# Transformer layer: self-attention, causal cross-attention, routed expert feed-forward, eight batches

A Trainium2 kernel in raw Bass, and a series of changes to it. Each change is traced through the code, then its result is given.

Each engine follows a hand-ordered event list inside `Fori(0, B)`, and explicit semaphores alone connect the lists. Per batch, the tensor engine forms projections in the two banks of `G` and scores in the two slots of `S`, while the scalar and vector engines evacuate, exponentiate, divide and normalize. Sync spreads the first attention's queries and keys through DRAM into `q_slots` and `k1st`, and Pool prepares constants, the reciprocal deviations and the token table. The vector engine's `search` keeps the largest keys in `found` by rounds of `max` and `match_replace` counted on `pick`. After the batch loop, gathered tokens pass through the experts in turns of `EU`, and Pool adds the results into `sums`.

## The inputs

The reference program's inputs, by name, type and shape:

~~~text
x: float32 [8, 512, 256]
ctx_1024: float32 [8, 512, 256]
L0_attn_Wq: float32 [256, 256]
L0_attn_bq: float32 [256]
L0_attn_Wk: float32 [256, 64]
L0_attn_bk: float32 [64]
L0_attn_Wv: float32 [256, 64]
L0_attn_bv: float32 [64]
L0_attn_Wo: float32 [256, 256]
L0_attn_bo: float32 [256]
L0_xattn_W_Q: float32 [16, 256, 64]
L0_xattn_W_K: float32 [16, 256, 64]
L0_xattn_W_V: float32 [16, 256, 64]
L0_xattn_W_O: float32 [16, 64, 256]
L0_xattn_b_Q: float32 [16, 64]
L0_xattn_b_K: float32 [16, 64]
L0_xattn_b_V: float32 [16, 64]
L0_xattn_b_O: float32 [256]
L0_ffn_gate_w: float32 [256, 64]
L0_ffn_shared_gate_w: float32 [256, 1]
L0_ffn_shared_gate_up_w: float32 [256, 1024]
L0_ffn_shared_down_w: float32 [512, 256]
L0_ffn_expert_gate_up_w: float32 [64, 256, 256]
L0_ffn_expert_down_w: float32 [64, 128, 256]
~~~

## The kernel

This version passes the check below. Parts that the changes do not touch are left out, as marked.

~~~python
from contextlib import ExitStack
import concourse.bass as bass
from concourse import mybir
F32 = mybir.dt.float32
F32R = mybir.dt.float32r
BF16 = mybir.dt.bfloat16
U32 = mybir.dt.uint32
ALU = mybir.AluOpType
ACT = mybir.ActivationFunctionType
AX_X = mybir.AxisListType.X
P = 128
B, SEQ, D = 8, 512, 256
TOK = B * SEQ
NT = SEQ // P
DC = D // P
H = 16
UNITS = H // 2
HD1, KV1 = 16, 4
HD2 = 64
STEPS = UNITS * NT
E, TOPK, CAP = 64, 8, 128
FS = 512
FI = 128
ROW = D + E
NROW = TOK + CAP
EPS = 1e-5
MASKED = -1e30
YS = 2
EU = 8
EARLY = 4
AHEAD = 12
PU = 4
TURNS = E // EU
FB = 4
def self_attention_timeline():
# ... lines 36 to 43 left out
    for x, (g, i) in enumerate(pairs):
# ... lines 45 to 47 left out
                later.append((x + 2, ("NT", pairs[x + AHEAD][0])))
        order.append(("X", (g, i)))
        for due in [d for d in later if d[0] <= x]:
            order.append(due[1])
            later.remove(due)
        if i % 2 == 1:
            later.append((x + 1, ("PV1", (g, i // 2))))
        if i == 2 * NT - 1:
            later += [(x + 2, ("E1", g)), (x + 3, ("SM", g)), (x + 5, ("RS", g))]
    order += [("PV1", (KV1 - 1, NT - 1)), ("E1", KV1 - 1), ("V2", 4), ("SM", KV1 - 1), ("V2", 5), ("RS", KV1 - 1)]
    return order
CROSS = {"tensor": ("SKT", "SQT", "STV", "ST"),
         "scalar": ("TSK", "TSQ", "TSV", "TS"),
         "vector": ("SRTKp", "SRTQ", "SRTp", "SRT")}
def cross_attention_timeline(engine):
# ... lines 63 to 81 left out
def head_timeline():
    return ([("xT", c) for c in range(DC)] + [("q1", c) for c in range(DC)] + [("k1", 0), ("v1", 0)] +
            [("cT", c) for c in range(DC)])
# ... lines 85 to 96 left out
USES = {"xT": ["xT"], "q1": ["q1"], "k1": ["k1"], "v1": ["v1"], "cT": ["cT"], "V2": ["V2"], "NT": ["nt"],
# ... lines 98 to 100 left out
def build(nc, x, ctx, Wq1, bq1, Wk1, bk1, Wv1, bv1, Wo1, bo1, WQ, WK, WV, WO, bQ, bK, bV, bO,
# ... lines 102 to 113 left out
    NG = len(g_index)
# ... lines 115 to 119 left out
    NS = len(s_index)
    HI_PARTS = ("q1", "k1", "K2", "Q2")
# ... lines 122 to 124 left out
    with ExitStack() as stack:
        def sb(name, shape, dt=F32):
            return stack.enter_context(nc.sbuf_tensor(name, shape, dt))
        def psum(name, shape, dt=F32):
            return stack.enter_context(nc.psum_tensor(name, shape, dt))
        def sem(name):
            return stack.enter_context(nc.semaphore(name))
        q_parts = nc.dram_tensor("q_parts", (2, H * HD1, SEQ), F32).ap()
        k_parts = nc.dram_tensor("k_parts", (2, KV1 * HD1, SEQ), F32).ap()
        table = nc.dram_tensor("token_table", (NROW, ROW), F32).ap()
        sums = [nc.dram_tensor(f"sum_{i}", (NROW, D), F32).ap() for i in range(YS)]
        S = psum("S", [P, 2, 2, 512])
        T = psum("T", [P, 2, 512])
        G = psum("G", [P, 2, 512])
# ... lines 139 to 165 left out
        cs = sb("cs", [P, NT, D])
        xT = sb("xT", [P, DC, SEQ])
        cT = sb("cT", [P, DC, SEQ])
        x1s = sb("x1s", [P, NT, D])
        x2s = sb("x2s", [P, NT, ROW])
        parts = sb("parts", [P, 2, 2, SEQ], F32R)
        q1st = sb("q1st", [P, 4, SEQ], F32R)
        k1st = sb("k1st", [P, KV1, SEQ], F32R)
        k2z = sb("k2z", [P, 2, 2, 2, SEQ], F32R)
        q_slots = [q1st[:, :, :], parts[:, :, :, :].rearrange("p a b n -> p (a b) n"),
                   k2z[:, 0, :, :, :].rearrange("p a b n -> p (a b) n")]
        KQ = 4 * HD1 + 1
        v1s = sb("v1s", [P, NT, KV1, 32])
        v2s = sb("v2s", [P, NT, H * HD2])
        k1parts = v2s[0:KV1 * HD1, 0, :].rearrange("p (s n) -> p s n", s=2).bitcast(F32R)
        negmax1 = sb("negmax1", [P, 2, 4, NT])
        negrow = sb("negrow", [4 * NT, P], F32R)
        rsum1 = sb("rsum1", [P, 4 * NT])
        probs = sb("probs", [P, 3, 2, SEQ])
        rwide = probs[:, 0, 0, :]
        pT = sb("pT", [P, 2, 2, NT, SEQ])
        p1 = pT[:, :, :, :, :].rearrange("p a b k n -> p (a b k) n").rearrange("p (k h) n -> p k h n", k=NT)
        zT = sb("zT", [P, UNITS, SEQ])
        stats = sb("stats", [P, NT, 6])
        mv = sb("mv", [P, NT, 2])
# ... lines 191 to 301 left out
        FIRST = None
        def g_uses(b, use, n):
            return g_first[use, n] + 1 if b is FIRST else G0 + b * NG + g_index[use, n] + 1
        def g_done_count(b, k):
            return 1 + k // 2 + 1 if b is FIRST else 1 + (G0 // 2) + b * (NG // 2) + k // 2 + 1
        def g_written(eng, b, use, n):
            eng.wait_ge(g_ready, g_uses(b, use, n))
        def head_no(b):
            return 0 if b is FIRST else b + 1
        def g_landed(eng, b, use, n):
            g = (g_first if b is FIRST else g_index)[use, n]
            eng.wait_ge(g_done[g % 2], g_done_count(b, g))
        def g_bank(use, n):
            return G[:, g_index[use, n] % 2, :]
        def g_sem(use, n):
            return g_done[g_index[use, n] % 2]
        def s_written(eng, b, kind, n, bank=1):
            eng.wait_ge(s_ready, 2 * (b * NS + s_index[kind, n]) + bank + 1)
        def s_landed(eng, b, *steps):
            need = {}
            for step in steps:
                k = s_index[step]
                need[k % 2] = max(need.get(k % 2, 0), k // 2 + 1)
            for k, count in sorted(need.items()):
                eng.wait_ge(s_done[k][1], 1 + b * (NS // 2) + count)
        def s_slot(kind, n):
            return S[:, s_index[kind, n] % 2, :, :]
        def s_sem(kind, n, bank):
            return s_done[s_index[kind, n] % 2][bank]
        def alone(eng):
            eng.sem_inc(passed, 1)
        def out_of(s):
            return [T, G][s % PU // 2][:, s % 2, :]
        CONSTS = 14
        W_CROSS = 13
        ROUND_STEPS = 2 * CAP // 8
        def step_no(b, n):
            return b * STEPS + n
        def turn(eng, copy, b, n):
            u, qt = n // NT, n % NT
            nk = qt + 1
            eng.wait_ge(t_ready, step_no(b, n) + 1)
            if u >= 2:
                g_written(eng, b, "PV2", u - 2)
            copy(pT[:, u % 2, :, 0:nk, qt * P:(qt + 1) * P],
                 T[:, :, 0:nk * P].rearrange("p j (k n) -> p j k n", k=nk)).then_inc(pt_ready, 1)
        block = stack.enter_context(nc.Block())
        @block.sync
        def _(sp):
# ... lines 351 to 359 left out
            def load_inputs(batch):
                sp.dma_start(xs[:], x[batch].rearrange("o (t p) d -> p (o t) d", p=P)).then_inc(x_in, 16)
                sp.dma_start(cs[:], ctx[batch].rearrange("o (t p) d -> p (o t) d", p=P)).then_inc(c_in, 16)
            def load_group(g):
                dst = q_slots[g % 3]
                for blk, part in enumerate((0, 1, 0, 1)):
                    sp.dma_start(dst[blk * HD1:(blk + 1) * HD1, :, :].bitcast(F32),
                                 q_parts[part, 4 * g * HD1:4 * (g + 1) * HD1, :].rearrange("(h d) n -> d h n", d=HD1)
                                 ).then_inc(q1_in[g % 3], 16)
                sp.dma_start(dst[KQ - 1:KQ, :, :].bitcast(F32), zero_row[:, :, :]).then_inc(q1_in[g % 3], 16)
            def spread_parts(b):
                for c in range(DC):
                    g_landed(sp, b, "q1", c)
                    for part in range(2):
                        sp.dma_start(q_parts[part, c * P:(c + 1) * P, :], parts[:, c, part, :].bitcast(F32)).then_inc(parts_out, 16)
                g_landed(sp, b, "k1", 0)
                sp.dma_start(k_parts.rearrange("s r n -> r s n"), k1parts.bitcast(F32)).then_inc(kparts_out, 16)
                sp.wait_ge(kparts_out, 16 * (head_no(b) + 1))
                for blk, part in enumerate((0, 0, 1, 1)):
                    sp.dma_start(k1st[blk * HD1:(blk + 1) * HD1, :, :].bitcast(F32),
                                 k_parts[part].rearrange("(h d) n -> d h n", d=HD1)).then_inc(k1_in, 16)
                sp.wait_ge(parts_out, 1 + 64 * (head_no(b) + 1))
                for g in range(3):
# ... lines 383 to 387 left out
            def place_maxima(b, g):
                g_landed(sp, b, "nt", g)
                sp.dma_start(q_slots[g % 3][KQ - 1:KQ, :, :].bitcast(F32),
                             negrow[:].bitcast(F32)).then_inc(nm_in[g % 3], 16)
            load_inputs(slice(0, 1))
            sp.wait_ge(consts, CONSTS)
            sp.wait_ge(ones_done, 4)
            spread_parts(FIRST)
            with sp.Fori(0, B) as b:
# ... lines 397 to 406 left out
            def weights(r, first_turn=False):
                for s in range(EU):
                    n = r * EU + s
                    if not first_turn:
                        sp.wait_ge(e_down, n + 1 - EU)
                    sp.dma_start(wup[:, s, :, :], eup_w[bass.ds(n, 1)].rearrange("o (c p) n -> p (o c) n", p=P)).then_inc(we_in[s], 16)
                    sp.dma_start(wdn[:, s, :], edown_w[bass.ds(n, 1)].rearrange("o p n -> p (o n)")).then_inc(we_in[s], 16)
            sp.wait_ge(k1_in, 64 * (B + 1))
            for g in range(3):
                sp.wait_ge(q1_in[g], 80 * (2 * B + 1 if g == 0 else B + 1))
            g_landed(sp, B - 1, "down", 1)
            sp.wait_ge(batch_out, 1 + B)
# ... lines 419 to 423 left out
            def load_sums(k, part):
                rows = bass.ds((FB * k + part) * SEQ, SEQ)
                for dst, src in ((fin, sums[0]), (fin1, sums[1])):
                    sp.dma_start(dst[part], src[rows, :].rearrange("(t p) n -> p t n", p=P)).then_inc(f_in[part], 16)
            for part in range(FB):
                load_sums(0, part)
            def store_pair(k):
                for part in range(FB):
                    sp.wait_ge(ln_done, NT * (2 * B + FB * k + part + 1))
                    sp.dma_start(out[bass.ds(FB * k + part, 1)].rearrange("o (t p) d -> p (o t) d", p=P), fin[part]).then_inc(f_out[part], 16)
            with sp.Fori(0, B // FB - 1) as k:
                store_pair(k)
                for part in range(FB):
                    sp.wait_ge(f_out[part], 16 * (k + 1))
                    load_sums(k + 1, part)
            store_pair(B // FB - 1)
            for part in range(FB):
                sp.wait_ge(f_out[part], 16 * (B // FB))
        start_at_1 = [base1, *g_done, *s_done[0], *s_done[1], pt_ready, parts_out, batch_out, keyv_done, keys_in, kept, pick]
        @block.gpsimd
        def _(pool):
            for counted in start_at_1:
                pool.sem_inc(counted, 1)
            nc.gpsimd.memset(ident[:], 0.0).then_inc(id_zero, 1)
            pool.wait_ge(id_zero, 1)
            nc.gpsimd.affine_select(out=ident[:], in_=ident[:], compare_op=ALU.not_equal, fill=1.0, base=0,
                                    pattern=[[-1, P]], channel_multiplier=1).then_inc(id_done, 1)
            nc.gpsimd.memset(wo1[:], 0.0).then_inc(id_zero, 1)
            nc.gpsimd.memset(v1s[:], 0.0).then_inc(id_zero, 1)
            pool.wait_ge(id_zero, 3)
            nc.gpsimd.memset(v1s[:, :, :, HD1:HD1 + 1], 1.0).then_inc(v1_done, 1)
            pool.wait_ge(w_head, 16 * 7)
            nc.gpsimd.tensor_scalar(wq1[:], wq1[:], HD1 ** -0.5, None, ALU.mult).then_inc(wprep, 1)
            nc.gpsimd.tensor_scalar(bq1c[:], bq1c[:], HD1 ** -0.5, None, ALU.mult).then_inc(wprep, 1)
            nc.gpsimd.memset(zero[:], 0.0).then_inc(consts, 1)
            nc.gpsimd.memset(k2z[:].bitcast(F32), 0.0).then_inc(consts, 1)
            nc.gpsimd.memset(maskb[:], 0.0).then_inc(consts, 1)
            nc.gpsimd.memset(minus_half[:], -0.5).then_inc(consts, 1)
            nc.gpsimd.memset(sum_rows[:], 0.0).then_inc(consts, 1)
            nc.gpsimd.memset(keys[:], 0.0).then_inc(consts, 1)
            nc.gpsimd.memset(found[:], 0.0).then_inc(consts, 1)
            nc.gpsimd.memset(turned[:], 0.0).then_inc(consts, 1)
            pool.wait_ge(consts, 8)
            nc.gpsimd.affine_select(out=sum_rows[:], in_=sum_rows[:], compare_op=ALU.not_equal, fill=1.0, base=-HD1,
                                    pattern=[[-32, 4]], channel_multiplier=1).then_inc(consts, 1)
            nc.gpsimd.affine_select(out=turned[:], in_=turned[:], compare_op=ALU.not_equal, fill=1.0, base=1 - P,
                                    pattern=[[1, P]], channel_multiplier=1).then_inc(consts, 1)
            nc.gpsimd.iota(token_key[:], pattern=[[-P, NT]], base=TOK, channel_multiplier=-1,
                           allow_small_or_imprecise_dtypes=True).then_inc(consts, 1)
            nc.gpsimd.iota(slot_no[:], pattern=[[0, 1]], base=0, channel_multiplier=1,
                           allow_small_or_imprecise_dtypes=True).then_inc(consts, 1)
            nc.gpsimd.affine_select(out=maskb[:], in_=maskb[:], compare_op=ALU.is_ge, fill=MASKED, base=0,
                                    pattern=[[-1, P]], channel_multiplier=1).then_inc(consts, 1)
            pool.wait_ge(id_done, 1)
            nc.gpsimd.tensor_copy(identb[:], ident[:]).then_inc(consts, 1)
            def residual1(b):
                pool.wait_ge(x_in, 16 * (head_no(b) + 1))
                if b is not FIRST:
                    g_written(pool, b, "x1T", 1)
                nc.gpsimd.tensor_tensor(x1s[:], xs[:], bo1r[:].rearrange("p (o n) -> p o n", o=1).to_broadcast([P, NT, D]),
                                        ALU.add).then_inc(base1, 1)
            residual1(FIRST)
            pool.wait_ge(w_cross, 16 * W_CROSS)
            nc.gpsimd.tensor_scalar(bqc[:], bqc[:], HD2 ** -0.5, None, ALU.mult).then_inc(wprep, 1)
            nc.gpsimd.tensor_scalar(wq2[:], wq2[:], HD2 ** -0.5, None, ALU.mult).then_inc(wprep, 1)
            for i in range(4):
                pool.dma_start(sums[1][i * 1024:(i + 1) * 1024, :].rearrange("(a p) n -> p a n", p=P),
# ... lines 491 to 494 left out
            def inverse_deviation(k):
                pool.wait_ge(ag_done, NT * (k + 1))
                alone(pool)
                nc.gpsimd.tensor_scalar(varps[:], mv[:, :, 1], EPS, None, ALU.add).then_inc(ve_done, 1)
                pool.wait_ge(ve_done, k + 1)
                nc.gpsimd.tensor_tensor(rstd[:], varps[:], minus_half[:], ALU.pow).then_inc(rs_done, 1)
            with pool.Fori(0, B) as b:
                for kind, n in order:
# ... lines 503 to 512 left out
                    elif kind == "keys":
                        pool.wait_ge(keyv_done, 1 + b + 1)
                        pool.dma_start(table[bass.ds(b * SEQ, SEQ), :].rearrange("(t p) n -> p t n", p=P), x2s[:]).then_inc(table_out, 16)
                    elif kind == "down" and n == 1:
                        pool.wait_ge(y0_done, 2 * (b + 1))
                        pool.dma_start(sums[0][bass.ds(b * SEQ, SEQ), :].rearrange("(t p) n -> p t n", p=P), y0s).then_inc(y0_out, 16)
                        for stored in (table_out, y0_out):
                            pool.wait_ge(stored, 16 * (b + 1))
                        pool.sem_inc(batch_out, 1)
            pool.wait_ge(zero_out, 16 * 7)
            def gather(s):
                alone(pool)
                pool.indirect_dma_start(out=xg[:, s, :], out_offset=None, in_=table,
                                        in_offset=bass.IndirectOffsetOnAxis(ap=idx_gather[:, s:s + 1], axis=0)).then_inc(xg_in[s], 16)
            def add_and_gather(r, first_turn=False, last_turn=False):
                for s in range(EU):
                    pool.wait_ge(e_yo, r * EU + s + 1)
                    if s >= YS:
                        pool.wait_ge(y_add[s - YS], 16 * (r + 1))
                    elif not first_turn:
                        pool.wait_ge(y_add[s - YS], 16 * r)
                    alone(pool)
                    pool.indirect_dma_start(out=sums[s % YS], out_offset=bass.IndirectOffsetOnAxis(ap=idx_add[:, s:s + 1], axis=0),
                                            in_=yo[:, s % PU, :], in_offset=None, compute_op=ALU.add).then_inc(y_add[s], 16)
                    if not last_turn:
                        gather(s)
            pool.wait_ge(idx0_done, 1)
            pool.wait_ge(kparts_out, 16 * (B + 1))
            for s in range(EU):
                gather(s)
            add_and_gather(0, first_turn=True)
            with pool.Fori(1, TURNS - 1) as r:
                add_and_gather(r)
            add_and_gather(TURNS - 1, last_turn=True)
# ... lines 547 to 549 left out
        def _(pe):
            pe.wait_ge(id_done, 1)
            pe.wait_ge(wprep, 2)
            def bank(b, use, n, *results):
                index = g_first if b is FIRST else g_index
                g = index[use, n]
                need = {g % 2: g - 2}
                for r in results:
                    need[index[r] % 2] = max(need.get(index[r] % 2, -2), index[r])
                for parity, k in sorted(need.items()):
                    if b is not FIRST or k >= 0:
                        pe.wait_ge(g_done[parity], g_done_count(b, k))
                return G[:, g % 2, :]
            def transposed(b, use, c, src):
                dst = bank(b, use, c)
                for t in range(NT):
                    i = nc.tensor.transpose(dst[:, t * P:(t + 1) * P], src[:, t, c * P:(c + 1) * P], ident[:])
                i.then_inc(g_ready, 1)
            def product(dst, lhs, rhs):
                n = len(lhs)
                for i, (a, m) in enumerate(zip(lhs, rhs)):
                    last = nc.tensor.matmul(dst, a, m, start=(i == 0), stop=(i == n - 1))
                return last
            def scores(b, kind, n, bank):
                k = s_index[kind, n]
                pe.wait_ge(s_done[k % 2][bank], 1 + b * (NS // 2) + k // 2)
                return S[:, k % 2, bank, :]
            def head_part(b, kind, n):
                if kind == "xT":
                    pe.wait_ge(x_in, 16 * (head_no(b) + 1))
                    transposed(b, "xT", n, xs)
                elif kind == "cT":
                    pe.wait_ge(c_in, 16 * (head_no(b) + 1))
                    transposed(b, "cT", n, cs)
                elif kind == "q1":
                    product(bank(b, "q1", n, ("xT", 0), ("xT", 1)), [wq1[:, c, n * P:(n + 1) * P] for c in range(DC)],
                            [xT[:, c, :] for c in range(DC)]).then_inc(g_ready, 1)
                elif kind == "k1":
                    product(bank(b, "k1", 0)[0:KV1 * HD1, :], [wk1[:, c, :] for c in range(DC)],
                            [xT[:, c, :] for c in range(DC)]).then_inc(g_ready, 1)
                elif kind == "v1":
                    dst = bank(b, "v1", 0)
                    for t in range(NT):
                        i = product(dst[:, t * 64:(t + 1) * 64], [xT[:, c, t * P:(t + 1) * P] for c in range(DC)],
                                    [wv1[:, c, :] for c in range(DC)])
                    i.then_inc(g_ready, 1)
            for kind, n in head:
                head_part(FIRST, kind, n)
            for c in range(DC):
                g_landed(pe, FIRST, "cT", c)
            pe.wait_ge(consts, CONSTS)
            pe.wait_ge(ones_done, 4)
            with pe.Fori(0, B) as b:
                for kind, n in order:
                    if (kind, n) in head:
                        head_part(b, kind, n)
                    elif kind == "V2":
                        t, half = n // 2, n % 2
                        pe.wait_ge(w_values, 16 * DC) if n == 0 else None
                        product(bank(b, "V2", n), [cT[:, c, t * P:(t + 1) * P] for c in range(DC)],
                                [wv2[:, c, half * 512:(half + 1) * 512] for c in range(DC)]).then_inc(g_ready, 1)
                    elif kind == "M":
                        g, i = n
                        if n == (0, 0):
                            pe.wait_ge(k1_in, 64 * (b + 1))
                        if i == 0:
                            pe.wait_ge(q1_in[g % 3], 80 * (b * (2 if g % 3 == 0 else 1) + g // 3 + 1))
                        for j in range(2):
                            nc.tensor.matmul(scores(b, "M", n, j), q_slots[g % 3][:, 2 * (i % 2) + j, (i // 2) * P:(i // 2 + 1) * P],
                                             k1st[:, g, :], start=True, stop=True).then_inc(s_ready, 1)
                    elif kind == "NT":
                        s_landed(pe, b, ("M", (n, 2 * NT - 1)))
                        dst = bank(b, "nt", n)
                        alone(pe)
                        nc.tensor.transpose(dst[0:4 * NT, 0:P], negmax1[:, n % 2, :, :].rearrange("p h t -> p (h t)"), ident[:]).then_inc(g_ready, 1)
                    elif kind == "X":
                        g, i = n
                        if i == 0:
                            pe.wait_ge(nm_in[g % 3], 16 * (b * (2 if g % 3 == 0 else 1) + g // 3 + 1))
                        for j in range(2):
                            nc.tensor.matmul(scores(b, "X", n, j), k1st[:, g, (i // 2) * P:(i // 2 + 1) * P],
                                             q_slots[g % 3][:, 2 * (i % 2) + j, :], start=True, stop=True).then_inc(s_ready, 1)
                    elif kind == "PV1":
                        g, kt = n
                        s_landed(pe, b, ("X", (g, 2 * kt)), ("X", (g, 2 * kt + 1)))
                        if kt == 0 and g >= 2:
                            pe.wait_ge(z_copied, b * KV1 + g - 1)
                        for h in range(4):
                            at = nc.tensor.matmul(T[32 * h:32 * h + 32, g % 2, :], v1s[:, kt, g, :], p1[:, kt, h, :],
# ... lines 639 to 641 left out
                    elif kind == "SM":
                        pe.wait_ge(z_copied, b * KV1 + n + 1)
                        dst = bank(b, "sm", n)
                        for t in range(NT):
# ... lines 646 to 651 left out
                                                  rwide[:, t * P:(t + 1) * P],
                                                  ident[:], start=True, stop=True)
                        at.then_inc(g_ready, 1)
                    elif kind in ("o1", "o2"):
                        w, chunks = (wo1, KV1) if kind == "o1" else (wo2, UNITS)
                        if kind == "o1":
                            pe.wait_ge(w_cross, 16 * W_CROSS) if n == 0 else None
                            pe.wait_ge(z_divided, KV1 * (b + 1))
                            dst = bank(b, "o1", n)
                        else:
                            dst = bank(b, "o2", n, *(("PV2", u) for u in range(UNITS)))
                        for t in range(2):
                            tt = 2 * n + t
                            i = product(dst[:, t * D:(t + 1) * D], [zT[:, u, tt * P:(tt + 1) * P] for u in range(chunks)],
                                        [w[:, u, :] for u in range(chunks)])
                        i.then_inc(g_ready, 1)
                    elif kind == "x1T":
                        pe.wait_ge(ln_done, (2 * b + 1) * NT)
                        transposed(b, "x1T", n, x1s)
                    elif kind == "Q2":
                        pe.wait_ge(wprep, 4) if n == 0 else None
                        product(bank(b, "q2", n, ("x1T", 0), ("x1T", 1)), [wq2[:, c, n * P:(n + 1) * P] for c in range(DC)],
                                [xT[:, c, :] for c in range(DC)]).then_inc(g_ready, 1)
                    elif kind == "K2":
                        pe.wait_ge(w_cross, 16 * W_CROSS) if n == 0 else None
                        product(bank(b, "k2", n), [wk2[:, c, n * P:(n + 1) * P] for c in range(DC)],
                                [cT[:, c, :] for c in range(DC)]).then_inc(g_ready, 1)
                    elif kind == "S2":
                        u, qt = n // NT, n % NT
                        w = (qt + 1) * P
                        if qt == 0:
# ... lines 683 to 686 left out
                        for j in range(2):
# ... lines 688 to 693 left out
                            nc.tensor.matmul(bank2[:, qt * P:w], identb[:], maskb[:], start=False, stop=False,
                                             skip_group_check=True)
                            nc.tensor.matmul(dst, hi, k2z[:, j, u % 2, 1, 0:w], start=False, stop=True).then_inc(s_ready, 1)
                    elif kind == "T2":
                        pe.wait_ge(pn_ready, step_no(b, n) + 1)
                        pe.wait_ge(pt_ready, 1 + step_no(b, n))
                        for j in range(2):
                            for kt in range(n % NT + 1):
                                i = nc.tensor.transpose(T[:, j, kt * P:(kt + 1) * P], probs[:, n % 3, j, kt * P:(kt + 1) * P], ident[:])
                        i.then_inc(t_ready, 1)
                    elif kind == "PV2":
                        pe.wait_ge(pt_ready, 1 + step_no(b, NT * n + NT))
                        dst = bank(b, "PV2", n, *(("V2", i) for i in range(2 * NT)))
                        for kt in range(NT):
                            for j in range(2):
# ... lines 709 to 736 left out
                        dst = bank(b, "down", n)
                        for t in range(2):
                            tt = 2 * n + t
                            i = product(dst[:, t * D:(t + 1) * D], [hid[:, f, tt * P:(tt + 1) * P] for f in range(FS // P)],
                                        [sdownw[:, f, :] for f in range(FS // P)])
                        i.then_inc(g_ready, 1)
            pe.wait_ge(pick, 1 + B * ROUND_STEPS + 2 * (CAP // 8 - EARLY))
            nc.tensor.transpose(T[:, 0, 0:P], found[:], ident[:]).then_inc(firstT, 1)
            pe.wait_ge(found_copied, 1)
            nc.tensor.matmul(T[:, 1, 0:E], turned[:], found_rows[:, E:2 * E], start=True, stop=True).then_inc(found_turned, 1)
            def bank_of(s):
                return S[:, s % PU // 2, s % 2, :]
            def tokens(r, s, first_turn):
                if s >= PU or not first_turn:
                    pe.wait_ge(e_act, r * EU + s + 1 - PU)
                pe.wait_ge(xg_in[s], 16 * (r + 1))
                for c in range(DC):
                    i = nc.tensor.transpose(bank_of(s)[:, c * P:(c + 1) * P], xg[:, s, c * P:(c + 1) * P], ident[:])
                i.then_inc(e_tr, 1)
            def up(r, s):
                pe.wait_ge(e_trs, r * EU + s + 1)
                pe.wait_ge(we_in[s % EU], 32 * (r + 1 if s >= 0 else r))
                for half in range(2):
                    i = product(bank_of(s % EU)[:, 256 + half * P:256 + (half + 1) * P],
                                [wup[:, s % EU, c, half * FI:(half + 1) * FI] for c in range(DC)],
                                [xgT[:, s % PU, c * P:(c + 1) * P] for c in range(DC)])
                i.then_inc(e_up, 1)
            def down(r, s, first_turn):
                pe.wait_ge(e_act, r * EU + s + 1)
                if s >= PU or not first_turn:
                    pe.wait_ge(e_yo, r * EU + s + 1 - PU)
                nc.tensor.matmul(out_of(s)[:, 0:D], act[:, s % PU, :], wdn[:, s % EU, :], start=True, stop=True).then_inc(e_down, 1)
            def experts(r, first_turn=False):
                for s in range(EU):
                    tokens(r, s, first_turn)
                    if s >= 1 or not first_turn:
                        up(r, s - 1)
                    if s >= 2 or not first_turn:
                        down(r, s - 2, first_turn)
# ... lines 776 to 782 left out
        def _(a):
            def evac(b, use, n, dst, bias=None):
                g_written(a, b, use, n)
                if bias is None:
                    nc.scalar.copy(dst, g_bank(use, n)).then_inc(g_sem(use, n), 1)
                else:
                    nc.scalar.activation(dst, g_bank(use, n), ACT.Identity, bias=bias).then_inc(g_sem(use, n), 1)
            def softmax(b, n):
                w = (n % NT + 1) * P
                a.wait_ge(nm_ready, step_no(b, n) + 1)
                if n >= 3:
                    a.wait_ge(t_ready, step_no(b, n - 2))
                for j in range(2):
                    nc.scalar.activation(probs[:, n % 3, j, 0:w], s_slot("S2", n)[:, j, 0:w], ACT.Exp, bias=negmax[:, n % 4, j:j + 1],
                                             accum_out=rowsum[:, n % 4, j:j + 1]).then_inc(s_sem("S2", n, j), 1)
            for c in range(DC):
                a.dma_start(wv2[:, c, :].rearrange("p (h e) -> p h e", h=H),
                            WV[:, c * P:(c + 1) * P, :].rearrange("h p e -> p h e"), allow_slow_non_contiguous=True).then_inc(w_values, 16)
            a.wait_ge(ones_done, 4)
            a.wait_ge(wprep, 2)
            def head_part(b, kind, n):
                if kind == "xT":
                    evac(b, kind, n, xT[:, n, :])
                elif kind == "cT":
                    evac(b, kind, n, cT[:, n, :])
                elif kind == "q1":
                    g_written(a, b, "q1", n)
                    a.wait_ge(parts_out, 1 + 64 * head_no(b))
                    nc.scalar.activation(parts[:, n, 0, :], g_bank("q1", n), ACT.Identity, bias=bq1c[:, n:n + 1]).then_inc(hi_done, 1)
                elif kind == "k1":
                    g_written(a, b, "k1", 0)
                    nc.scalar.activation(k1parts[:, 0, :], g_bank("k1", 0)[0:64, :], ACT.Identity, bias=bk1c[:]).then_inc(hi_done, 1)
            for kind, n in head:
                head_part(FIRST, kind, n)
            for g in range(3):
                a.wait_ge(q1_in[g], 80)
            cross_loads = [
                (bkc[:], bK.rearrange("(u j) e -> (j e) u", j=2)),
                (bqc[:], bQ.rearrange("(u j) e -> (j e) u", j=2)),
                (bvc[:], bV.rearrange("(u j) e -> (j e) u", j=2)),
                (bo2r[:], bO.rearrange("(o n) -> o n", o=1).to_broadcast([P, D])),
                (wo2[:], WO.rearrange("(u j) e d -> (j e) u d", j=2)),
# ... lines 825 to 834 left out
            for dst, src in cross_loads:
                a.dma_start(dst, src, allow_slow_non_contiguous=True).then_inc(w_cross, 16)
            for dst, src in ((gw[:, :, 0:E], gate_w), (gw[:, :, E:E + 1], sgate_w), (supw[:], sup_w), (sdownw[:], sdown_w)):
                a.dma_start(dst, src.rearrange("(c p) n -> p c n", p=P), allow_slow_non_contiguous=True).then_inc(w_ffn, 16)
            a.wait_ge(consts, CONSTS)
            with a.Fori(0, B) as b:
                for kind, n in batch_timeline("scalar"):
                    if (kind, n) in head:
                        head_part(b, kind, n)
                    elif kind in ("x1T", "x2T"):
                        evac(b, kind, n, xT[:, n, :])
                    elif kind == "V2":
                        if n >= NT or n % 2 == 0:
                            evac(b, "V2", n, v2s[:, n // 2, n % 2 * 512:(n % 2 + 1) * 512])
                    elif kind == "Q2":
                        g_written(a, b, "q2", n)
                        nc.scalar.activation(parts[:, n % 2, 0, :], g_bank("q2", n), ACT.Identity, bias=bqc[:, n:n + 1]).then_inc(hi_done, 1)
                    elif kind == "K2":
                        if n == 0:
                            a.wait_ge(w_cross, 16 * W_CROSS)
                        g_written(a, b, "k2", n)
                        for j in range(2):
                            r = slice(64 * j, 64 * j + 64)
                            i = nc.scalar.activation(k2z[r, j, n % 2, 0, :], g_bank("k2", n)[r, :], ACT.Identity, bias=bkc[r, n:n + 1])
                        i.then_inc(hi_done, 1)
                    elif kind == "NT":
                        g_written(a, b, "nt", n)
                        if n >= 1:
                            a.wait_ge(nm_in[(n - 1) % 3], 16 * (b * (2 if (n - 1) % 3 == 0 else 1) + (n - 1) // 3 + 1))
                        nc.scalar.copy(negrow[:], g_bank("nt", n)[0:4 * NT, 0:P]).then_inc(g_sem("nt", n), 1)
                    elif kind == "X":
# ... lines 866 to 868 left out
                        for j in range(2):
                            s_written(a, b, "X", n, j)
                            nc.scalar.activation(p1[:, i // 2, 2 * (i % 2) + j, :], s_slot("X", n)[:, j, :], ACT.Exp).then_inc(s_sem("X", n, j), 1)
                    elif kind == "E1":
                        a.wait_ge(z_ready, b * KV1 + n + 1)
                        nc.scalar.copy(zT[:, n, :], T[:, n % 2, :]).then_inc(z_copied, 1)
                    elif kind == "S2":
# ... lines 876 to 897 left out
            def hidden(r, s):
                a.wait_ge(e_up, r * EU + s + 1)
                nc.scalar.activation(ath[:, s % PU, :], S[:, s % PU // 2, s % 2, 256:256 + FI], ACT.Tanh, scale=0.5).then_inc(e_tanh, 1)
# ... lines 901 to 913 left out
        def _(v):
            def low_part(b, event, dst, src, bias, hi):
                v.wait_ge(hi_done, hi_first[event] + 1 if b is FIRST else len(hi_first) + b * len(hi_index) + hi_index[event] + 1)
                return nc.vector.scalar_tensor_tensor(out=dst, in0=src, scalar=bias, in1=hi.bitcast(F32), op0=ALU.add, op1=ALU.subtract)
            def maxima(b, n):
                w = (n % NT + 1) * P
                s_written(v, b, "S2", n)
                nc.vector.tensor_reduce(negmax[:, n % 4, :], s_slot("S2", n)[:, :, 0:w], AX_X, ALU.max, negate=True).then_inc(nm_ready, 1)
            def divide(b, n):
                w = (n % NT + 1) * P
                s_landed(v, b, ("S2", n))
                nc.vector.reciprocal(rrow[:, n % 4, :], rowsum[:, n % 4, :]).then_inc(rr_ready, 1)
                v.wait_ge(rr_ready, step_no(b, n) + 1)
                for j in range(2):
                    i = nc.vector.tensor_scalar(probs[:, n % 3, j, 0:w], probs[:, n % 3, j, 0:w], rrow[:, n % 4, j:j + 1], None, ALU.mult)
                i.then_inc(pn_ready, 1)
            def statistics(k, tile, half):
                v.wait_ge(res_done, 2 * k + half + 1)
                for t in (2 * half, 2 * half + 1):
                    nc.vector.bn_stats(stats[:, t, :], tile[:, t, 0:D]).then_inc(st_done, 1)
            def aggregate(k):
                v.wait_ge(st_done, NT * (k + 1))
                alone(v)
                for t in range(NT):
                    nc.vector.bn_aggr(mv[:, t, :], stats[:, t, :]).then_inc(ag_done, 1)
            def normalize(k, tile):
                v.wait_ge(rs_done, k + 1)
                for t in range(NT):
                    nc.vector.tensor_scalar(tile[:, t, 0:D], tile[:, t, 0:D], mv[:, t, 0:1], rstd[:, t:t + 1],
                                            ALU.subtract, ALU.mult).then_inc(ln_done, 1)
            def search(b, r):
                at = 1 + b * ROUND_STEPS + 2 * (r - EARLY if r >= EARLY else CAP // 8 - EARLY + r)
                v.wait_ge(pick, at)
                alone(v)
                nc.vector.max(found[:, 8 * r:8 * r + 8], keys[:]).then_inc(pick, 1)
                v.wait_ge(pick, at + 1)
                alone(v)
                nc.vector.match_replace(keys[:], found[:, 8 * r:8 * r + 8], keys[:], 0.0).then_inc(pick, 1)
            nc.vector.memset(q1st[:].bitcast(F32), 0.0).then_inc(ones_done, 1)
            nc.vector.memset(parts[:].bitcast(F32), 0.0).then_inc(ones_done, 1)
            nc.vector.memset(k1st[KQ - 1:, :, :].bitcast(F32), 0.0).then_inc(ones_done, 1)
            v.wait_ge(ones_done, 3)
            nc.vector.memset(k1st[KQ - 1:KQ, :, :].bitcast(F32), 1.0).then_inc(ones_done, 1)
            v.wait_ge(wprep, 2)
            def head_part(b, kind, n):
                if kind == "q1":
                    low_part(b, ("q1", n), parts[:, n, 1, :], g_bank("q1", n), bq1c[:, n:n + 1], parts[:, n, 0, :]).then_inc(g_sem("q1", n), 1)
                elif kind == "k1":
                    low_part(b, ("k1", 0), k1parts[:, 1, :], g_bank("k1", 0)[0:64, :], bk1c[:], k1parts[:, 0, :]).then_inc(g_sem("k1", 0), 1)
                elif kind == "v1":
                    if b is FIRST:
                        v.wait_ge(v1_done, 1)
                    g_written(v, b, "v1", 0)
                    for t in range(NT):
                        i = nc.vector.tensor_tensor(v1s[:, t, :, 0:HD1], g_bank("v1", 0)[:, t * 64:(t + 1) * 64].rearrange("p (h d) -> p h d", h=KV1),
                                                    bv1r[:].rearrange("p (h d) -> p h d", h=KV1), ALU.add)
                    i.then_inc(g_sem("v1", 0), 1)
# ... lines 971 to 973 left out
            with v.Fori(0, B) as b:
                for kind, n in batch_timeline("vector"):
# ... lines 976 to 1035 left out
                    elif kind == "gate":
# ... lines 1037 to 1041 left out
                        GS = 10
                        at = [0]
                        def link(i):
                            at[0] += 1
                            i.then_inc(gate_step, 1)
                            v.wait_ge(gate_step, b * GS + at[0])
                            alone(v)
                        def wide(t):
                            return t.rearrange("p (t o) -> p t o", o=1).to_broadcast([P, NT, E])
# ... lines 1051 to 1122 left out
            def experts(r, first_turn=False, last_turn=False):
                for s in range(EU):
                    if s >= 1 or not first_turn:
                        hidden(r, s - 1, first_turn)
                    if s >= 2 or not first_turn:
                        output(r, s - 2, first_turn, last_turn and s >= 2)
# ... lines 1129 to 1145 left out
_INS = ["x", "ctx_1024", "L0_attn_Wq", "L0_attn_bq", "L0_attn_Wk", "L0_attn_bk", "L0_attn_Wv", "L0_attn_bv",
# ... lines 1147 to 1149 left out
def kernel(**inputs):
# ... lines 1151 to 1156 left out
    for name in _INS:
        a = _np.ascontiguousarray(inputs[name])
        arrays[f"in_{name}_dram"] = a
        args.append(nc.dram_tensor(f"in_{name}_dram", a.shape, _mybir.dt.from_np(a.dtype), kind="ExternalInput").ap())
    out = nc.dram_tensor("out_0_dram", (B, SEQ, D), F32, kind="ExternalOutput").ap()
# ... lines 1162 to 1165 left out
~~~

## The check

Each version is built for the chip and then run in the instruction-level simulator with its race detector on. The run must end, and the outputs must be finite and agree with the reference within bounds. A version can fail by a data race (a PSUM bank conflict among them), a semaphore race, a deadlock, NaN or inf, wrong values, a read of memory that it has not written, or a refusal by the build. The simulator fills memory that was never written with NaN and refuses most reads of bytes that still belong to an earlier tile.

## Change 1, to the kernel above

This one passes the check and is taken as given; a later change starts from it.

~~~diff
--- before.py
+++ after.py
@@ -169,6 +169,7 @@
         x1s = sb("x1s", [P, NT, D])
         x2s = sb("x2s", [P, NT, ROW])
         parts = sb("parts", [P, 2, 2, SEQ], F32R)
+        k1parts = sb("k1parts", [KV1 * HD1, 2, SEQ], F32R)
         q1st = sb("q1st", [P, 4, SEQ], F32R)
         k1st = sb("k1st", [P, KV1, SEQ], F32R)
         k2z = sb("k2z", [P, 2, 2, 2, SEQ], F32R)
@@ -177,11 +178,10 @@
         KQ = 4 * HD1 + 1
         v1s = sb("v1s", [P, NT, KV1, 32])
         v2s = sb("v2s", [P, NT, H * HD2])
-        k1parts = v2s[0:KV1 * HD1, 0, :].rearrange("p (s n) -> p s n", s=2).bitcast(F32R)
         negmax1 = sb("negmax1", [P, 2, 4, NT])
         negrow = sb("negrow", [4 * NT, P], F32R)
         rsum1 = sb("rsum1", [P, 4 * NT])
-        probs = sb("probs", [P, 3, 2, SEQ])
+        probs = sb("probs", [P, 2, 2, SEQ])
         rwide = probs[:, 0, 0, :]
         pT = sb("pT", [P, 2, 2, NT, SEQ])
         p1 = pT[:, :, :, :, :].rearrange("p a b k n -> p (a b k) n").rearrange("p (k h) n -> p k h n", k=NT)
@@ -373,7 +373,7 @@
                     for part in range(2):
                         sp.dma_start(q_parts[part, c * P:(c + 1) * P, :], parts[:, c, part, :].bitcast(F32)).then_inc(parts_out, 16)
                 g_landed(sp, b, "k1", 0)
-                sp.dma_start(k_parts.rearrange("s r n -> r s n"), k1parts.bitcast(F32)).then_inc(kparts_out, 16)
+                sp.dma_start(k_parts.rearrange("s r n -> r s n"), k1parts[:].bitcast(F32)).then_inc(kparts_out, 16)
                 sp.wait_ge(kparts_out, 16 * (head_no(b) + 1))
                 for blk, part in enumerate((0, 0, 1, 1)):
                     sp.dma_start(k1st[blk * HD1:(blk + 1) * HD1, :, :].bitcast(F32),
@@ -537,7 +537,6 @@
                     if not last_turn:
                         gather(s)
             pool.wait_ge(idx0_done, 1)
-            pool.wait_ge(kparts_out, 16 * (B + 1))
             for s in range(EU):
                 gather(s)
             add_and_gather(0, first_turn=True)
@@ -699,7 +698,7 @@
                         pe.wait_ge(pt_ready, 1 + step_no(b, n))
                         for j in range(2):
                             for kt in range(n % NT + 1):
-                                i = nc.tensor.transpose(T[:, j, kt * P:(kt + 1) * P], probs[:, n % 3, j, kt * P:(kt + 1) * P], ident[:])
+                                i = nc.tensor.transpose(T[:, j, kt * P:(kt + 1) * P], probs[:, n % 2, j, kt * P:(kt + 1) * P], ident[:])
                         i.then_inc(t_ready, 1)
                     elif kind == "PV2":
                         pe.wait_ge(pt_ready, 1 + step_no(b, NT * n + NT))
@@ -790,10 +789,10 @@
             def softmax(b, n):
                 w = (n % NT + 1) * P
                 a.wait_ge(nm_ready, step_no(b, n) + 1)
-                if n >= 3:
-                    a.wait_ge(t_ready, step_no(b, n - 2))
+                if n >= 2:
+                    a.wait_ge(t_ready, step_no(b, n - 1))
                 for j in range(2):
-                    nc.scalar.activation(probs[:, n % 3, j, 0:w], s_slot("S2", n)[:, j, 0:w], ACT.Exp, bias=negmax[:, n % 4, j:j + 1],
+                    nc.scalar.activation(probs[:, n % 2, j, 0:w], s_slot("S2", n)[:, j, 0:w], ACT.Exp, bias=negmax[:, n % 4, j:j + 1],
                                              accum_out=rowsum[:, n % 4, j:j + 1]).then_inc(s_sem("S2", n, j), 1)
             for c in range(DC):
                 a.dma_start(wv2[:, c, :].rearrange("p (h e) -> p h e", h=H),
@@ -814,8 +813,6 @@
                     nc.scalar.activation(k1parts[:, 0, :], g_bank("k1", 0)[0:64, :], ACT.Identity, bias=bk1c[:]).then_inc(hi_done, 1)
             for kind, n in head:
                 head_part(FIRST, kind, n)
-            for g in range(3):
-                a.wait_ge(q1_in[g], 80)
             cross_loads = [
                 (bkc[:], bK.rearrange("(u j) e -> (j e) u", j=2)),
                 (bqc[:], bQ.rearrange("(u j) e -> (j e) u", j=2)),
@@ -845,13 +842,13 @@
                         evac(b, kind, n, xT[:, n, :])
                     elif kind == "V2":
                         if n >= NT or n % 2 == 0:
+                            if n == 0:
+                                a.wait_ge(w_cross, 16 * W_CROSS)
                             evac(b, "V2", n, v2s[:, n // 2, n % 2 * 512:(n % 2 + 1) * 512])
                     elif kind == "Q2":
                         g_written(a, b, "q2", n)
                         nc.scalar.activation(parts[:, n % 2, 0, :], g_bank("q2", n), ACT.Identity, bias=bqc[:, n:n + 1]).then_inc(hi_done, 1)
                     elif kind == "K2":
-                        if n == 0:
-                            a.wait_ge(w_cross, 16 * W_CROSS)
                         g_written(a, b, "k2", n)
                         for j in range(2):
                             r = slice(64 * j, 64 * j + 64)
@@ -925,7 +922,7 @@
                 nc.vector.reciprocal(rrow[:, n % 4, :], rowsum[:, n % 4, :]).then_inc(rr_ready, 1)
                 v.wait_ge(rr_ready, step_no(b, n) + 1)
                 for j in range(2):
-                    i = nc.vector.tensor_scalar(probs[:, n % 3, j, 0:w], probs[:, n % 3, j, 0:w], rrow[:, n % 4, j:j + 1], None, ALU.mult)
+                    i = nc.vector.tensor_scalar(probs[:, n % 2, j, 0:w], probs[:, n % 2, j, 0:w], rrow[:, n % 4, j:j + 1], None, ALU.mult)
                 i.then_inc(pn_ready, 1)
             def statistics(k, tile, half):
                 v.wait_ge(res_done, 2 * k + half + 1)
~~~

## Change 2, to the kernel above

~~~diff
--- before.py
+++ after.py
@@ -51,9 +51,10 @@
             order.append(due[1])
             later.remove(due)
         if i % 2 == 1:
-            later.append((x + 1, ("PV1", (g, i // 2))))
+            later.append((x + 2, ("PV1", (g, i // 2))))
         if i == 2 * NT - 1:
-            later += [(x + 2, ("E1", g)), (x + 3, ("SM", g)), (x + 5, ("RS", g))]
+            later += [(x + 3, ("E1", g)), (x + 5, ("SM", g)), (x + 7, ("RS", g))]
+    assert {event for _, event in later} == {("PV1", (KV1 - 1, NT - 1)), ("E1", KV1 - 1), ("SM", KV1 - 1), ("RS", KV1 - 1)}
     order += [("PV1", (KV1 - 1, NT - 1)), ("E1", KV1 - 1), ("V2", 4), ("SM", KV1 - 1), ("V2", 5), ("RS", KV1 - 1)]
     return order
 CROSS = {"tensor": ("SKT", "SQT", "STV", "ST"),
@@ -427,16 +428,16 @@
                     sp.dma_start(dst[part], src[rows, :].rearrange("(t p) n -> p t n", p=P)).then_inc(f_in[part], 16)
             for part in range(FB):
                 load_sums(0, part)
-            def store_pair(k):
+            def store_results(k):
                 for part in range(FB):
                     sp.wait_ge(ln_done, NT * (2 * B + FB * k + part + 1))
                     sp.dma_start(out[bass.ds(FB * k + part, 1)].rearrange("o (t p) d -> p (o t) d", p=P), fin[part]).then_inc(f_out[part], 16)
             with sp.Fori(0, B // FB - 1) as k:
-                store_pair(k)
+                store_results(k)
                 for part in range(FB):
                     sp.wait_ge(f_out[part], 16 * (k + 1))
                     load_sums(k + 1, part)
-            store_pair(B // FB - 1)
+            store_results(B // FB - 1)
             for part in range(FB):
                 sp.wait_ge(f_out[part], 16 * (B // FB))
         start_at_1 = [base1, *g_done, *s_done[0], *s_done[1], pt_ready, parts_out, batch_out, keyv_done, keys_in, kept, pick]
@@ -605,7 +606,8 @@
                         head_part(b, kind, n)
                     elif kind == "V2":
                         t, half = n // 2, n % 2
-                        pe.wait_ge(w_values, 16 * DC) if n == 0 else None
+                        if n == 0:
+                            pe.wait_ge(w_values, 16 * DC)
                         product(bank(b, "V2", n), [cT[:, c, t * P:(t + 1) * P] for c in range(DC)],
                                 [wv2[:, c, half * 512:(half + 1) * 512] for c in range(DC)]).then_inc(g_ready, 1)
                     elif kind == "M":
@@ -655,7 +657,8 @@
                     elif kind in ("o1", "o2"):
                         w, chunks = (wo1, KV1) if kind == "o1" else (wo2, UNITS)
                         if kind == "o1":
-                            pe.wait_ge(w_cross, 16 * W_CROSS) if n == 0 else None
+                            if n == 0:
+                                pe.wait_ge(w_cross, 16 * W_CROSS)
                             pe.wait_ge(z_divided, KV1 * (b + 1))
                             dst = bank(b, "o1", n)
                         else:
@@ -669,11 +672,13 @@
                         pe.wait_ge(ln_done, (2 * b + 1) * NT)
                         transposed(b, "x1T", n, x1s)
                     elif kind == "Q2":
-                        pe.wait_ge(wprep, 4) if n == 0 else None
+                        if n == 0:
+                            pe.wait_ge(wprep, 4)
                         product(bank(b, "q2", n, ("x1T", 0), ("x1T", 1)), [wq2[:, c, n * P:(n + 1) * P] for c in range(DC)],
                                 [xT[:, c, :] for c in range(DC)]).then_inc(g_ready, 1)
                     elif kind == "K2":
-                        pe.wait_ge(w_cross, 16 * W_CROSS) if n == 0 else None
+                        if n == 0:
+                            pe.wait_ge(w_cross, 16 * W_CROSS)
                         product(bank(b, "k2", n), [wk2[:, c, n * P:(n + 1) * P] for c in range(DC)],
                                 [cT[:, c, :] for c in range(DC)]).then_inc(g_ready, 1)
                     elif kind == "S2":
~~~

The change schedules PV1, E1, SM and RS later in self_attention_timeline, asserts what remains in later, renames store_pair and rewrites conditional waits as if statements. Two things are to be checked: whether each PV1 reads its p1 rows before the next group's X overwrites them, and whether the events left in later are exactly those the closing order += line appends, in a workable order.

X of pair (g, i) stands at x = 8g + i. PV1(g, kt) is appended at i = 2kt + 1 and now falls due at 8g + 2kt + 3. `p1` has no group index, so X(g + 1, 2kt), at 8g + 2kt + 8, reuses row kt. On the tensor engine PV1 therefore stands five pairs ahead of that X. The scalar Exp that overwrites the row waits through `s_written` for that X, and matmuls complete in program order, so PV1 has finished reading.

For a group, PV1(g, 3) falls at 8g + 9, E1 at 8g + 10, SM at 8g + 12 and RS at 8g + 14, which keeps the chain of `z_ready` and `z_copied` in order. The loop ends at x = 31. PV1(3, 2) is due at 31 and RS of group 2 at 30, so both are emitted. PV1(3, 3), E1, SM and RS of group 3 are due at 33, 34, 36 and 38 and remain, just the four asserted. The closing line appends them in that order. The rename and the `if` statements leave the same instructions.

Verdict: it passes the check.

Result: the version passed the check.

## Change 3, on top of change 2

This one passes the check and is taken as given; a later change starts from it.

~~~diff
--- before.py
+++ after.py
@@ -657,8 +657,7 @@
                     elif kind in ("o1", "o2"):
                         w, chunks = (wo1, KV1) if kind == "o1" else (wo2, UNITS)
                         if kind == "o1":
-                            if n == 0:
-                                pe.wait_ge(w_cross, 16 * W_CROSS)
+                            pe.wait_ge(w_cross, 16 * W_CROSS) if n == 0 else None
                             pe.wait_ge(z_divided, KV1 * (b + 1))
                             dst = bank(b, "o1", n)
                         else:
~~~

## Change 4, on top of change 3

~~~diff
--- before.py
+++ after.py
@@ -598,16 +598,13 @@
                 head_part(FIRST, kind, n)
             for c in range(DC):
                 g_landed(pe, FIRST, "cT", c)
-            pe.wait_ge(consts, CONSTS)
-            pe.wait_ge(ones_done, 4)
             with pe.Fori(0, B) as b:
                 for kind, n in order:
                     if (kind, n) in head:
                         head_part(b, kind, n)
                     elif kind == "V2":
                         t, half = n // 2, n % 2
-                        if n == 0:
-                            pe.wait_ge(w_values, 16 * DC)
+                        pe.wait_ge(w_values, 16 * DC) if n == 0 else None
                         product(bank(b, "V2", n), [cT[:, c, t * P:(t + 1) * P] for c in range(DC)],
                                 [wv2[:, c, half * 512:(half + 1) * 512] for c in range(DC)]).then_inc(g_ready, 1)
                     elif kind == "M":
@@ -671,13 +668,11 @@
                         pe.wait_ge(ln_done, (2 * b + 1) * NT)
                         transposed(b, "x1T", n, x1s)
                     elif kind == "Q2":
-                        if n == 0:
-                            pe.wait_ge(wprep, 4)
+                        pe.wait_ge(wprep, 4) if n == 0 else None
                         product(bank(b, "q2", n, ("x1T", 0), ("x1T", 1)), [wq2[:, c, n * P:(n + 1) * P] for c in range(DC)],
                                 [xT[:, c, :] for c in range(DC)]).then_inc(g_ready, 1)
                     elif kind == "K2":
-                        if n == 0:
-                            pe.wait_ge(w_cross, 16 * W_CROSS)
+                        pe.wait_ge(w_cross, 16 * W_CROSS) if n == 0 else None
                         product(bank(b, "k2", n), [wk2[:, c, n * P:(n + 1) * P] for c in range(DC)],
                                 [cT[:, c, :] for c in range(DC)]).then_inc(g_ready, 1)
                     elif kind == "S2":
~~~

The change drops the tensor engine's consts and ones_done waits before its batch loop and writes three conditional waits as expressions. Two things are to be checked: whether the first M matmul is ordered after the memsets of q1st and k1st through q1_in and k1_in, and whether the tensor engine's first reads of identb, maskb, sum_rows and k2z are ordered after Pool's writes.

Pool raises `consts` 14 times and the vector engine raises `ones_done` four times. Sync executes `sp.wait_ge(consts, CONSTS)` and `sp.wait_ge(ones_done, 4)` ahead of `spread_parts(FIRST)`, and both numbers are the full totals. Its four `k1st` loads come after that and bring `k1_in` to 4 × 16 = 64. The first M waits for `64 * (b + 1)` = 64 and for 80 on `q1_in[0]`, the five DMAs of `load_group`. The memsets of `q1st` and `k1st`, the row of ones included, thus precede M.

The same 64 on `k1_in` stands behind all 14 constants, so any read after M(0, 0) is covered. `k2z` is read as `q_slots[2]` by group 2's M. SM, whose matmul lines are left out and are the likely reader of `sum_rows`, waits on `z_copied`, which needs E1, PV1, X and M in turn. S2 reads `identb` and `maskb` on queries made from x1T, which waits on `ln_done` after self-attention. The head before the loop needs `ident` and the scaled weights, held by `id_done` and `wprep`. The rewritten conditional waits emit the same instructions.

Verdict: it passes the check.

Result: the version passed the check.

## Change 5, on top of change 1

~~~diff
--- before.py
+++ after.py
@@ -739,7 +739,7 @@
                             i = product(dst[:, t * D:(t + 1) * D], [hid[:, f, tt * P:(tt + 1) * P] for f in range(FS // P)],
                                         [sdownw[:, f, :] for f in range(FS // P)])
                         i.then_inc(g_ready, 1)
-            pe.wait_ge(pick, 1 + B * ROUND_STEPS + 2 * (CAP // 8 - EARLY))
+            pe.wait_ge(pick, (B + 1) * ROUND_STEPS)
             nc.tensor.transpose(T[:, 0, 0:P], found[:], ident[:]).then_inc(firstT, 1)
             pe.wait_ge(found_copied, 1)
             nc.tensor.matmul(T[:, 1, 0:E], turned[:], found_rows[:, E:2 * E], start=True, stop=True).then_inc(found_turned, 1)
~~~

The change replaces the count the tensor engine waits for on pick, before it transposes found, with (B + 1) * ROUND_STEPS. Two things are to be checked: whether the initial increment and all the search rounds together raise pick to (B + 1) * ROUND_STEPS, and whether the last max into found has completed when the wait is met.

`pick` starts at 1 through `start_at_1`, and each `search` adds two. A selection fills the 128 columns of `found` in `CAP // 8` = 16 rounds, 32 counts. The formula for `at` gives rounds 4 to 15 the offsets 0 to 22 and rounds 0 to 3 the offsets 24 to 30, so a selection opens at the end of one stretch of 32 and closes in the next. Eight stretches reach 1 + 256 = 257. The last batch's twelve remaining rounds end with `search(B, 15)`, which waits at 279 and leaves 281. The new wait is 9 × 32 = 288, the `max` of `search(B, 3)`, the fourth round of a selection for a ninth batch; `TOK = B * SEQ` holds eight.

The last `max` into `found` has completed by 281, but the wait is never met. The tensor engine stops before transposing `found`, so its later `tokens`, `up` and `down` never issue. `e_tr`, `e_up` and `e_down` stay at zero, the scalar engine's `hidden` needs `e_up`, and no engine can advance `pick`: a deadlock.

Verdict: it deadlocks.

Result: the version deadlocked.

~~~text
DeadlockException: Deadlock detected!
simulate(): machine quiescent with 27 timeline(s) still parked — deadlock:
  core 0 I-2431: parked on DeviceAcquire { device: Engine { engine: PE, component: WAIT_STAGE }, role: OTHER, parts: DeviceParts { mask: 65535, mode: 0 } }
  core 0 I-2431: parked on SemWait { wait: SyncWait { sync_type: semaphore, id: 161, ant_name: Some("pick"), wait_mode: sem_ge_imm, wait_value: Some(288), wait_reg: None }, receive_overhead_ns: 29 }
  core 0 I-2433: parked on DeviceAcquire { device: Engine { engine: PE, component: WAIT_STAGE }, role: OTHER, parts: DeviceParts { mask: 65535, mode: 0 } }
  core 0 I-2435: parked on DeviceAcquire { device: Engine { engine: PE, component: WAIT_STAGE }, role: OTHER, parts: DeviceParts { mask: 65535, mode: 0 } }
[cut]
~~~
